# Fewer PE semaphore increments (per stage or per group of four tiles), with deeper weight and hidden rings in the AdaLN, linear-attention and sorted-MoE kernel

A Trainium2 kernel in raw Bass, reviewed for correctness before it was run.

## The reference

~~~python
import numpy as np
import jax
import jax.numpy as jnp
def _softmax(x, axis=-1):
    return jax.nn.softmax(x, axis=axis)
def _gelu(x):
    return jax.nn.gelu(x, approximate=True)
def _silu(x):
    return jax.nn.silu(x)
def _sigmoid(x):
    return jax.nn.sigmoid(x)
def _layernorm(x, axis=-1, eps=1e-05):
    m = jnp.mean(x, axis=axis, keepdims=True)
    v = jnp.var(x, axis=axis, keepdims=True)
    return (x - m) / jnp.sqrt(v + eps)
def _scatter_add(tgt, idx, src, axis=0):
    return tgt.at[idx].add(src)
def _segment_sum(src, seg, n):
    return jax.ops.segment_sum(src, seg, n)
kernel_name = 'mk_adaln_d1_jaxref_r8_420d3e'
def setup_inputs(seed: int=0):
    np.random.seed(seed)
    _w = jnp.asarray
    def _L0_attn_setup():
        import jax, jax.numpy as jnp
        import numpy as np
        B, S, D = (4, 512, 128)
        H = 8
        DK = D // H
        DV = D // H
        KLEPE = 5
        ROPE_BASE = 10000.0
        def rotate_half(x):
            x1, x2 = jnp.split(x, 2, axis=-1)
            return jnp.concatenate([-x2, x1], axis=-1)
        def rope_sin_cos(seq_len, dim):
            inv_freq = 1.0 / ROPE_BASE ** (jnp.arange(0, dim, 2, dtype=jnp.float32) / dim)
            freqs = jnp.arange(seq_len, dtype=jnp.float32)[:, None] * inv_freq[None, :]
            emb = jnp.concatenate([freqs, freqs], axis=-1)
            return (jnp.sin(emb), jnp.cos(emb))
        def mala_attn(q, k, v):
            sin, cos = rope_sin_cos(q.shape[1], q.shape[-1])
            sin, cos = (sin[None, :, None, :], cos[None, :, None, :])
            q = q * cos + rotate_half(q) * sin
            k = k * cos + rotate_half(k) * sin
            scale = q.shape[-1] ** (-0.5)
            seq_len = q.shape[1]
            kv = jnp.einsum('bshd,bshe->bhde', k, v)
            ksum = k.sum(axis=1)
            vsum = v.sum(axis=1)
            num = jnp.einsum('bshd,bhde->bshe', q, kv) * scale + vsum[:, None, :, :]
            den = jnp.einsum('bshd,bhd->bsh', q, ksum) * scale + seq_len
            return num / den[..., None]
        def lepe_conv(v, w, b):
            Bb, Ss = (v.shape[0], v.shape[1])
            x = v.transpose(0, 2, 3, 1).reshape(Bb, H * DV, Ss)
            y = jax.lax.conv_general_dilated(x, w, window_strides=(1,), padding=[(KLEPE // 2, KLEPE // 2)], dimension_numbers=('NCH', 'OIH', 'NCH'), feature_group_count=H * DV)
            y = y + b[None, :, None]
            return y.reshape(Bb, H, DV, Ss).transpose(0, 3, 1, 2)
        key = jax.random.key(seed)
        ks = jax.random.split(key, 8)
        w = 0.02
        return {'hidden_states': jax.random.normal(ks[0], (B, S, D), dtype=jnp.float32), 'Wq': jax.random.normal(ks[1], (D, D), dtype=jnp.float32) * w, 'Wk': jax.random.normal(ks[2], (D, D), dtype=jnp.float32) * w, 'Wv': jax.random.normal(ks[3], (D, D), dtype=jnp.float32) * w, 'Wg': jax.random.normal(ks[4], (D, D), dtype=jnp.float32) * w, 'Wo': jax.random.normal(ks[5], (D, D), dtype=jnp.float32) * w, 'lepe_w': jax.random.normal(ks[6], (D, 1, KLEPE), dtype=jnp.float32) * 0.1, 'lepe_b': jnp.zeros((D,), dtype=jnp.float32)}
    _L0_attn_in = _L0_attn_setup()
    def _L0_ffn_setup():
        import jax, jax.numpy as jnp
        import numpy as np
        B, S, D, H, E, K = (4, 256, 128, 256, 8, 2)
        TEMP = 5.0
        EPS = 1e-09
        key = jax.random.key(seed)
        k_x, k_wg, k_w1, k_w2 = jax.random.split(key, 4)
        scale = 0.02
        return {'x': jax.random.normal(k_x, (B, S, D), dtype=jnp.float32), 'Wg': jax.random.normal(k_wg, (D, E), dtype=jnp.float32) * scale, 'bg': jnp.zeros((E,), dtype=jnp.float32), 'W1': jax.random.normal(k_w1, (E, D, H), dtype=jnp.float32) * scale, 'b1': jnp.zeros((E, H), dtype=jnp.float32), 'W2': jax.random.normal(k_w2, (E, H, D), dtype=jnp.float32) * scale, 'b2': jnp.zeros((E, D), dtype=jnp.float32)}
    _L0_ffn_in = _L0_ffn_setup()
    _L0_c = _w((lambda *s: np.random.randn(*s).astype(np.float32) * 0.05)(8, 128))
    _L0_wmod = _w((lambda *s: np.random.randn(*s).astype(np.float32) * 0.05)(128, 6 * 128) * 128 ** (-0.5))
    _d = {'L0_attn_hidden_states': _L0_attn_in['hidden_states'], 'L0_attn_Wq': _L0_attn_in['Wq'], 'L0_attn_Wk': _L0_attn_in['Wk'], 'L0_attn_Wv': _L0_attn_in['Wv'], 'L0_attn_Wg': _L0_attn_in['Wg'], 'L0_attn_Wo': _L0_attn_in['Wo'], 'L0_attn_lepe_w': _L0_attn_in['lepe_w'], 'L0_attn_lepe_b': _L0_attn_in['lepe_b'], 'L0_ffn_Wg': _L0_ffn_in['Wg'], 'L0_ffn_bg': _L0_ffn_in['bg'], 'L0_ffn_W1': _L0_ffn_in['W1'], 'L0_ffn_b1': _L0_ffn_in['b1'], 'L0_ffn_W2': _L0_ffn_in['W2'], 'L0_ffn_b2': _L0_ffn_in['b2'], 'L0_c': _L0_c, 'L0_wmod': _L0_wmod}
    _x0 = _d['L0_attn_hidden_states']
    _d['L0_attn_hidden_states'] = jax.random.normal(jax.random.fold_in(jax.random.key(seed), 1), (8, 1024, 128), dtype=_x0.dtype)
    del _x0
    return _d
def reference(L0_attn_hidden_states, L0_attn_Wq, L0_attn_Wk, L0_attn_Wv, L0_attn_Wg, L0_attn_Wo, L0_attn_lepe_w, L0_attn_lepe_b, L0_ffn_Wg, L0_ffn_bg, L0_ffn_W1, L0_ffn_b1, L0_ffn_W2, L0_ffn_b2, L0_c, L0_wmod):
    def _L0_attn_ref(hidden_states, Wq, Wk, Wv, Wg, Wo, lepe_w, lepe_b):
        import jax, jax.numpy as jnp
        import numpy as np
        B, S, D = (4, 512, 128)
        H = 8
        DK = D // H
        DV = D // H
        KLEPE = 5
        ROPE_BASE = 10000.0
        def rotate_half(x):
            x1, x2 = jnp.split(x, 2, axis=-1)
            return jnp.concatenate([-x2, x1], axis=-1)
        def rope_sin_cos(seq_len, dim):
            inv_freq = 1.0 / ROPE_BASE ** (jnp.arange(0, dim, 2, dtype=jnp.float32) / dim)
            freqs = jnp.arange(seq_len, dtype=jnp.float32)[:, None] * inv_freq[None, :]
            emb = jnp.concatenate([freqs, freqs], axis=-1)
            return (jnp.sin(emb), jnp.cos(emb))
        def mala_attn(q, k, v):
            sin, cos = rope_sin_cos(q.shape[1], q.shape[-1])
            sin, cos = (sin[None, :, None, :], cos[None, :, None, :])
            q = q * cos + rotate_half(q) * sin
            k = k * cos + rotate_half(k) * sin
            scale = q.shape[-1] ** (-0.5)
            seq_len = q.shape[1]
            kv = jnp.einsum('bshd,bshe->bhde', k, v)
            ksum = k.sum(axis=1)
            vsum = v.sum(axis=1)
            num = jnp.einsum('bshd,bhde->bshe', q, kv) * scale + vsum[:, None, :, :]
            den = jnp.einsum('bshd,bhd->bsh', q, ksum) * scale + seq_len
            return num / den[..., None]
        def lepe_conv(v, w, b):
            Bb, Ss = (v.shape[0], v.shape[1])
            x = v.transpose(0, 2, 3, 1).reshape(Bb, H * DV, Ss)
            y = jax.lax.conv_general_dilated(x, w, window_strides=(1,), padding=[(KLEPE // 2, KLEPE // 2)], dimension_numbers=('NCH', 'OIH', 'NCH'), feature_group_count=H * DV)
            y = y + b[None, :, None]
            return y.reshape(Bb, H, DV, Ss).transpose(0, 3, 1, 2)
        Bb, Ss, _ = hidden_states.shape
        q = (hidden_states @ Wq.T).reshape(Bb, Ss, H, DK)
        k = (hidden_states @ Wk.T).reshape(Bb, Ss, H, DK)
        v = (hidden_states @ Wv.T).reshape(Bb, Ss, H, DV)
        o_gate = hidden_states @ Wg.T
        o = mala_attn(q, k, v) + lepe_conv(v, lepe_w, lepe_b)
        o = o.reshape(Bb, Ss, H * DV) * o_gate
        return o @ Wo.T
    def _L0_ffn_ref(x, Wg, bg, W1, b1, W2, b2):
        import jax, jax.numpy as jnp
        import numpy as np
        B, S, D, H, E, K = (4, 256, 128, 256, 8, 2)
        TEMP = 5.0
        EPS = 1e-09
        logits = jnp.einsum('bsd,de->bse', x, Wg) + bg
        probs = jax.nn.softmax(logits / TEMP, axis=-1)
        vals, idx = jax.lax.top_k(probs, K)
        onehot = jax.nn.one_hot(idx, E, dtype=x.dtype)
        mask = jnp.einsum('bske,bsk->bse', onehot, vals)
        gates = mask / (jnp.sum(mask, axis=-1, keepdims=True) + EPS)
        h = jax.nn.gelu(jnp.einsum('bsd,edh->besh', x, W1) + b1[None, :, None, :], approximate=False)
        out = jnp.einsum('besh,ehd->besd', h, W2) + b2[None, :, None, :]
        y = jnp.einsum('bse,besd->bsd', gates, out)
        return y
    x = L0_attn_hidden_states
    mod = (_silu(L0_c) @ L0_wmod).reshape(L0_c.shape[0], 6, 1, -1)
    sa, ca, ga, sb, cb, gb = (mod[:, 0], mod[:, 1], mod[:, 2], mod[:, 3], mod[:, 4], mod[:, 5])
    ga = (2 * (ga >= 0) - 1) * jnp.maximum(jnp.abs(ga), 0.25)
    gb = (2 * (gb >= 0) - 1) * jnp.maximum(jnp.abs(gb), 0.25)
    h = _layernorm(x, axis=-1) * (1 + ca) + sa
    x = x + ga * _L0_attn_ref(h, L0_attn_Wq, L0_attn_Wk, L0_attn_Wv, L0_attn_Wg, L0_attn_Wo, L0_attn_lepe_w, L0_attn_lepe_b)
    h = _layernorm(x, axis=-1) * (1 + cb) + sb
    x = x + gb * _L0_ffn_ref(h, L0_ffn_Wg, L0_ffn_bg, L0_ffn_W1, L0_ffn_b1, L0_ffn_W2, L0_ffn_b2)
    return x
_drawn_inputs = setup_inputs
def setup_inputs(seed=0):
    import zlib
    import numpy as np
    out = dict(_drawn_inputs(seed))
    spreads = {'L0_attn_lepe_b': (0.0, 0.8),
     'L0_ffn_bg': (0.0, 0.734),
     'L0_ffn_b1': (0.0, 0.8),
     'L0_ffn_b2': (0.0, 1.402)}
    factors = {'L0_attn_Wq': 8.0,
     'L0_attn_Wk': 8.0,
     'L0_attn_Wv': 8.0,
     'L0_attn_Wg': 8.0,
     'L0_attn_Wo': 8.0,
     'L0_attn_lepe_w': 8.0,
     'L0_ffn_Wg': 3.473,
     'L0_ffn_W1': 8.0,
     'L0_ffn_W2': 7.631,
     'L0_c': 2.993,
     'L0_wmod': 2.909}
    for name, (base, spread) in spreads.items():
        noise = np.random.default_rng([zlib.crc32(name.encode()), seed]).standard_normal(out[name].shape)
        drawn = base * np.exp(spread * noise) if base else spread * noise
        out[name] = jnp.asarray(drawn.astype(out[name].dtype))
    for name, factor in factors.items():
        out[name] = (out[name] * factor).astype(out[name].dtype)
    return out
~~~

## The kernel before

This version passed the check below.

Parts that the change does not touch are left out, as marked.

~~~python
from contextlib import ExitStack
import concourse.bass as bass
from concourse import mybir
F32 = mybir.dt.float32
F32R = mybir.dt.float32r
U32 = mybir.dt.uint32
I32 = mybir.dt.int32
ALU = mybir.AluOpType
ACT = mybir.ActivationFunctionType
AX_X = mybir.AxisListType.X
P = 128
B, S, D = 8, 1024, 128
HEADS, DK = 8, 16
TAPS = 5
PAD = TAPS // 2
E, HID = 8, 256
HH = HID // P
J = S // P
CH = 2
CT = S // CH
JC = CT // P
TOP = 2
TILES = (TOP * S + E * (P - 1)) // P
ROWS = TILES * P
GROUP = 4
GROUPS = -(-TILES // GROUP)
PAIRS = -(-TILES // 2)
WCOLS = 2 * HID + HH
TEMP = 5.0
EPS_GATE = 1e-9
EPS_LN = 1e-5
FAR = -3e38
BEGIN = [0, 164, 323, 482, 646, 807, 968, 1130]
BEGIN_EXPERTS = [0, 161, 323, 484, 646, 809, 991, 1151]
AT = {"load": -117, "zero": -35, "stat1_0": -84, "stat1_1": -76, "pow1": -55, "app1_0": -44, "app1_1": -37,
# ... lines 36 to 54 left out
EXPERTS = ("w", "xg", "xsT", "l1", "l2", "oev", "ost", "gat", "b2", "comb", "fin", "store")
BY_TICK = sorted((at + (BEGIN_EXPERTS if name.partition("_")[0] in EXPERTS else BEGIN)[b], b, k, name)
# ... lines 57 to 61 left out
USES = {"qkv": lambda n: [f"qkv_{2 * n}", f"qkv_{2 * n + 1}"], "vT": lambda n: ["vT_0", "vT_1"],
# ... lines 63 to 66 left out
BANKS = 3
ORDER = []
schedule(lambda b, kind, n: ORDER.extend((use, b) for use in USES[kind](n)) if kind in USES else None)
PLACE = {use: k for k, use in enumerate(ORDER)}
# ... lines 71 to 73 left out
def adaln_moe_kernel(nc, x, wqkvg, wo, wmod, c_t, lepe, w_route, b_route, w_all, b2, rope, consts, out):
    with ExitStack() as ctx:
        def sb(name, shape, dt=F32):
            return ctx.enter_context(nc.sbuf_tensor(name, shape, dt))
        def ps(name, shape):
            return ctx.enter_context(nc.psum_tensor(name, shape, F32))
        def sem(name):
            return ctx.enter_context(nc.semaphore(name))
        def dram(name, shape):
            return nc.dram_tensor(name, shape, F32, kind="Internal").ap()
        LAG = 5
        SORTS = 4
        wmod_f = sb("wmod_f", [P, 6 * D])
        wqkvg_f = sb("wqkvg_f", [P, 4 * D])
        wo_f = sb("wo_f", [P, D])
        cond, silu = sb("cond", [P, B]), sb("silu", [P, B])
# ... lines 90 to 99 left out
        before, every = sb("before", [P, P], F32R), sb("every", [P, P], F32R)
        zero = sb("zero", [P, GROUP * D])
        minus_half = sb("minus_half", [P, J])
        var_eps = [sb(f"var_eps{i}", [P, J]) for i in range(2)]
# ... lines 104 to 113 left out
        xn = sb("xn", [P, J, D])
        h1 = [sb(f"h1_{i}", [P, S]) for i in range(2)]
        qk_cos = [sb(f"qk_cos{i}", [P, 2, 2 * D]) for i in range(2)]
        qk_sin = [sb(f"qk_sin{i}", [P, 2, 2 * D]) for i in range(2)]
        qk = sb("qk", [P, J, 2 * D])
        v = sb("v", [P, J, D + 1])
        v_t = sb("v_t", [P, S + 2 * PAD])
        v_sums, v_sum = sb("v_sums", [P, CH]), sb("v_sum", [P, 1])
        kv_s, ksum_s = sb("kv_s", [P, D]), sb("ksum_s", [P, HEADS])
        q_t = sb("q_t", [P, S])
        den, rden = sb("den", [P, J * HEADS]), sb("rden", [P, J * HEADS])
        rden_x = sb("rden_x", [P, J * HEADS, DK])
        heads, conv = sb("heads", [P, S]), sb("conv", [P, S])
        x1 = [sb(f"x1_{i}", [P, J, D]) for i in range(LAG)]
        xn2 = [sb(f"xn2_{i}", [P, J, D]) for i in range(2)]
        h2_t = sb("h2_t", [P, S])
        logit, key = sb("logit", [P, J, E]), sb("key", [P, J, E])
        below, th, one_minus, inv_minus, root, power = (sb(n, [P, J * E + J]) for n in (
            "below", "th", "one_minus", "inv_minus", "root", "power"))
        top, key_top = sb("top", [P, J]), sb("key_top", [P, J])
        hot = sb("hot", [P, TOP, J * E])
        chosen = sb("chosen", [P, (J + 1) * E], F32R)
        z, total = sb("z", [P, J]), sb("total", [P, J])
        picked = sb("picked", [P, TOP, J * E])
        gates = sb("gates", [P, J, E])
        gates_t = [sb(f"gates_t{i}", [J * E, P]) for i in range(LAG)]
        gate2 = [sb(f"gate2_{i}", [P, TOP, J]) for i in range(LAG)]
        over = sb("over", [P, E, E])
        n_tiles, base, ends = sb("n_tiles", [P, E]), sb("base", [P, E]), sb("ends", [P, E])
        place = sb("place", [P, J * E])
        slots = [sb(f"slots{i}", [P, TOP * J], U32) for i in range(LAG)]
        past = sb("past", [1, TILES, E - 1])
        owner = [sb(f"owner{i}", [1, TILES], I32) for i in range(LAG)]
        x_sort = [dram(f"x_sort{i}", (ROWS, D)) for i in range(SORTS)]
        o_sort = [dram(f"o_sort{i}", (ROWS, D)) for i in range(2)]
        W_RING, XG_RING, XS_RING, HID_RING, O_RING = 8, 3, 2, 2, 2
        wbuf = [sb(f"wbuf{i}", [P, WCOLS]) for i in range(W_RING)]
        xg = [sb(f"xg{i}", [P, GROUP, D]) for i in range(XG_RING)]
        xs_t = [sb(f"xs_t{i}", [P, GROUP * P]) for i in range(XS_RING)]
        hid = [sb(f"hid{i}", [P, 2, HH, P]) for i in range(HID_RING)]
        o_s = [sb(f"o_s{i}", [P, GROUP, D]) for i in range(O_RING)]
        og = sb("og", [P, TOP, J, D])
        u = sb("u", [P, J, D])
        y = [sb(f"y{i}", [P, JC, D]) for i in range(CH)]
        bank = [ps(f"bank{i}", [P, 512]) for i in range(BANKS)]
        ps_x = ps("ps_x", [P, GROUP * P])
        ps_hid = [ps(f"ps_hid{i}", [P, 2, HH, P]) for i in range(2)]
        ps_o = ps("ps_o", [P, GROUP, D])
        ps_z = ps("ps_z", [P, 512])
        s_w = {k: sem(f"s_w_{k}") for k in ("mod", "attn", "ident", "small")}
        s_set, s_silu = sem("s_set"), sem("s_silu")
        s_mod_ps, s_mod, s_chain = sem("s_mod_ps"), sem("s_mod"), sem("s_chain")
        s_gab_dram, s_gab, s_wog = sem("s_gab_dram"), sem("s_gab"), sem("s_wog")
        s_zero = [sem(f"s_zero{i}") for i in range(SORTS)]
        s_tri = sem("s_tri")
        s_x = [sem(f"s_in{i}") for i in range(2)]
        s_stats, s_mv, s_veps, s_pw, s_rstd = ([sem(f"{n}{i}") for i in range(2)]
                                               for n in ("s_stats", "s_mv", "s_veps", "s_pw", "s_rstd"))
        s_xn, s_xT, s_h1 = sem("s_xn"), sem("s_xT"), sem("s_h1")
        s_qkv, s_rot, s_v, s_qk = sem("s_qkv"), sem("s_rot"), sem("s_v"), sem("s_qk")
        s_vT, s_vt, s_kv, s_kvs = sem("s_vT"), sem("s_vt"), sem("s_kv"), sem("s_kvs")
        s_qT, s_qt, s_den, s_rden = sem("s_qT"), sem("s_qt"), sem("s_den"), sem("s_rden")
        s_dens, s_rx, s_rT, s_nm = sem("s_dens"), sem("s_rx"), sem("s_rT"), sem("s_nm")
        s_num, s_attn, s_tap, s_conv = sem("s_num"), sem("s_attn"), sem("s_tap"), sem("s_conv")
        s_sum, s_gate = sem("s_sum"), sem("s_gate")
        s_ot, s_out, s_x1, s_xn2 = sem("s_ot"), sem("s_out"), sem("s_x1"), sem("s_xn2")
# ... lines 180 to 182 left out
        s_scat = [sem(f"s_scat{i}") for i in range(SORTS)]
        s_wb = [sem(f"s_wb{i}") for i in range(W_RING)]
        s_xg = [sem(f"s_xg{i}") for i in range(XG_RING)]
        s_xsT, s_xs, s_l1, s_gelu, s_l2, s_oe = (sem(n) for n in ("s_xsT", "s_xs", "s_l1", "s_gelu", "s_l2", "s_oe"))
        s_os = [sem(f"s_os{i}") for i in range(O_RING)]
        s_gat = [sem(f"s_gat{j}") for j in range(J)]
        s_b2, s_first, s_comb, s_fin = sem("s_b2"), sem("s_first"), sem("s_comb"), sem("s_fin")
        s_y = sem("s_y")
        s_store = [sem(f"s_store{c}") for c in range(CH)]
        ROUTE = 35
        SETS = 3
        READ = {"kv": [(s_kvs, 1, 1)], "den": [(s_dens, 1, 1)]}
# ... lines 195 to 203 left out
        for j in range(J):
            READ[f"qkv_{j}"] = [(s_v, J, j + 1)]
        READ["logit"], READ["prefix"], READ["gT"] = [(s_route, ROUTE, 1)], [(s_route, ROUTE, 29)], [(s_gt, 1, 1)]
        def of(use, b):
            return bank[PLACE[use, b] % BANKS]
        def nth(b, t):
            return b * TILES + t
        def group(b, g):
            return b * GROUPS + g
        def couple(b, h):
            return b * PAIRS + h
        def couple_tiles(n):
            return range(2 * n, min(2 * n + 2, TILES))
        def ring_count(k, ring):
            return 16 * (k // ring + 1)
        ctx.enter_context(nc.allow_low_precision(reason="whole numbers"))
        block = ctx.enter_context(nc.Block())
        @block.sync
        def _(sp):
            def stage(b, kind, n):
                if kind == "load":
                    if b >= 2:
                        sp.wait_ge(s_x1, CH * (b - 1))
                    sp.dma_start(xs[b % 2][:, :, :], x[b].rearrange("(j p) d -> p j d", p=P)).then_inc(s_x[b % 2], 16)
                elif kind == "zero" and b < SORTS:
                    for g in range(GROUPS):
                        first, last = g * GROUP, min((g + 1) * GROUP, TILES)
                        sp.dma_start(x_sort[b][first * P:last * P, :].rearrange("(t p) d -> p t d", p=P),
                                     zero[:, 0:(last - first) * D].rearrange("p (t d) -> p t d", d=D)).then_inc(s_zero[b], 16)
                elif kind == "w":
                    k = nth(b, n)
                    if n == 0:
                        sp.wait_ge(s_owner, b + 1)
                    if k >= W_RING:
                        old_b, old_t = divmod(k - W_RING, TILES)
                        sp.wait_ge(s_l2, couple(old_b, old_t // 2) + 1)
                    e = sp.value_load(owner[b % LAG][0:1, n:n + 1], min_val=0, max_val=E - 1)
                    sp.dma_start(wbuf[k % W_RING][:, :], w_all[bass.ds(e, 1)].rearrange("a p f -> (a p) f"))\
                        .then_inc(s_wb[k % W_RING], 16)
                elif kind == "xg":
                    k, first = group(b, n), n * GROUP
                    many = min(GROUP, TILES - first)
                    if n == 0:
                        sp.wait_ge(s_scat[b % SORTS], 16 * TOP * J * (b // SORTS + 1))
                    if k >= XG_RING:
                        sp.wait_ge(s_xsT, k - XG_RING + 1)
                    sp.dma_start(xg[k % XG_RING][:, 0:many, :],
                                 x_sort[b % SORTS][first * P:(first + many) * P, :].rearrange("(t p) d -> p t d", p=P))\
                        .then_inc(s_xg[k % XG_RING], 16)
                elif kind == "store":
                    sp.wait_ge(s_y, CH * b + n + 1)
                    sp.dma_start(out[b][n * CT:(n + 1) * CT].rearrange("(j p) d -> p j d", p=P), y[n][:, :, :])\
                        .then_inc(s_store[n], 16)
            sp.dma_start(wmod_f[:, :], wmod).then_inc(s_w["mod"], 16)
            stage(0, "load", 0)
            sp.dma_start(rope_f[:, :, :, :], rope).then_inc(s_w["small"], 16)
            sp.dma_start(wo_f[:, :], wo).then_inc(s_w["small"], 16)
            sp.dma_start(lepe_f[:, :], lepe).then_inc(s_w["small"], 16)
            sp.dma_start(wr_f[:, :], w_route).then_inc(s_w["small"], 16)
            sp.dma_start(br_f[:, :], b_route.partition_broadcast(P)).then_inc(s_w["small"], 16)
            sp.dma_start(b2_f[:, :], b2).then_inc(s_w["small"], 16)
            sp.wait_ge(s_mod, 3)
            sp.dma_start(gab_dram, gab_row[:, :]).then_inc(s_gab_dram, 16)
            sp.wait_ge(s_gab_dram, 16)
            sp.dma_start(gab[:, :, :], gab_dram.partition_broadcast(P)).then_inc(s_gab, 16)
            sp.wait_ge(s_set, SETS)
            schedule(lambda b, kind, n: None if (b, kind) == (0, "load") else stage(b, kind, n))
            sp.wait_ge(s_store[0], 16 * B)
            sp.wait_ge(s_store[1], 16 * B)
        @block.tensor
        def _(pe):
            def bank_free(use, b):
                old = owner_before(use, b)
                if old is not None:
                    for s_read, per, n in READ[old[0]]:
                        pe.wait_ge(s_read, old[1] * per + n)
            def stage(b, kind, n):
                i = b % 2
                if kind == "xT":
                    pe.wait_ge(s_xn, CH * b + n + 1)
                    bank_free(f"xT_{n}", b)
                    for j in range(JC):
                        last = pe.transpose(of(f"xT_{n}", b)[:, j * P:(j + 1) * P], xn[:, n * JC + j, :], ident)
                    last.then_inc(s_xT, 1)
                elif kind == "qkv":
                    if b == 0 and n == 0:
                        pe.wait_ge(s_w["attn"], 16)
                    if n % 2 == 0:
                        pe.wait_ge(s_h1, CH * b + n // 2 + 1)
                    for j in (2 * n, 2 * n + 1):
                        t = slice(j * P, (j + 1) * P)
                        bank_free(f"qkv_{j}", b)
                        pe.matmul(of(f"qkv_{j}", b)[:, 0:3 * D], h1[i][:, t], wqkvg_f[:, 0:3 * D], start=True, stop=True)\
                            .then_inc(s_qkv, 1)
                elif kind == "vT":
                    pe.wait_ge(s_v, J * (b + 1))
                    for c in range(CH):
                        bank_free(f"vT_{c}", b)
                        for j in range(JC):
                            last = pe.transpose(of(f"vT_{c}", b)[:, j * P:(j + 1) * P], v[:, c * JC + j, 0:D], ident)
                        last.then_inc(s_vT, 1)
                elif kind == "kv":
                    pe.wait_ge(s_qk, J // 2 * (b + 1))
                    bank_free("kv", b)
                    for j in range(J):
                        last = pe.matmul(of("kv", b)[:, 0:D + 1], qk[:, j, D:2 * D], v[:, j, :], start=(j == 0),
                                         stop=(j == J - 1))
                    last.then_inc(s_kv, 1)
                elif kind == "qT":
                    pe.wait_ge(s_qk, J // 2 * (b + 1))
                    for c in range(CH):
                        bank_free(f"qT_{c}", b)
                        for j in range(JC):
                            last = pe.transpose(of(f"qT_{c}", b)[:, j * P:(j + 1) * P], qk[:, c * JC + j, 0:D], ident)
                        last.then_inc(s_qT, 1)
                elif kind == "den":
                    pe.wait_ge(s_kvs, b + 1)
                    pe.wait_ge(s_qt, CH * (b + 1))
                    bank_free("den", b)
                    for j in range(J):
                        last = pe.matmul(of("den", b)[:, j * HEADS:(j + 1) * HEADS], q_t[:, j * P:(j + 1) * P],
                                         ksum_s[:, :], start=True, stop=True)
                    last.then_inc(s_den, 1)
                elif kind == "dn":
                    t = slice(n * CT, (n + 1) * CT)
                    bank_free(f"num_{n}", b)
                    pe.matmul(of(f"num_{n}", b)[:, :], kv_s[:, :], q_t[:, t], start=True, stop=True).then_inc(s_nm, 1)
                    pe.wait_ge(s_rx, CH * b + n + 1)
                    bank_free(f"rden_{n}", b)
                    for j in range(JC):
                        k = (n * JC + j) * HEADS
                        last = pe.transpose(of(f"rden_{n}", b)[:, j * P:(j + 1) * P],
                                            rden_x[:, k:k + HEADS, :].rearrange("p h d -> p (h d)"), ident)
                    last.then_inc(s_rT, 1)
                elif kind == "gate":
                    bank_free(f"gate_{n}", b)
                    pe.matmul(of(f"gate_{n}", b)[:, :], wqkvg_f[:, 3 * D:], h1[i][:, n * CT:(n + 1) * CT], start=True,
                              stop=True).then_inc(s_gate, 1)
                elif kind == "out":
                    if b == 0 and n == 0:
                        pe.wait_ge(s_wog, 1)
                    pe.wait_ge(s_ot, CH * b + n + 1)
                    bank_free(f"out_{n}", b)
                    for j in range(JC):
                        t = n * JC + j
                        last = pe.matmul(of(f"out_{n}", b)[:, j * P:(j + 1) * P], heads[:, t * P:(t + 1) * P], wo_g[:, b, :],
                                         start=True, stop=True)
                    last.then_inc(s_out, 1)
                elif kind == "x1T":
# ... lines 353 to 357 left out
                elif kind == "logit":
# ... lines 359 to 362 left out
                    for j in range(J):
                        last = pe.matmul(of("logit", b)[:, j * E:(j + 1) * E], h2_t[:, j * P:(j + 1) * P], wr_f[:, :],
                                         start=True, stop=True)
                    last.then_inc(s_lg, 1)
                elif kind == "prefix":
# ... lines 368 to 371 left out
                    pos = of("prefix", b)[:, 0:(J + 1) * E]
                    pe.matmul(pos, before[:, :], chosen[:, :], start=True, stop=False)
                    for k in range(1, J + 1):
                        last = pe.matmul(pos[:, k * E:], every[:, :], chosen[:, 0:(J + 1 - k) * E], start=False,
# ... lines 376 to 381 left out
                elif kind == "xsT":
                    k = group(b, n)
                    pe.wait_ge(s_xg[k % XG_RING], ring_count(k, XG_RING))
                    if k >= 1:
                        pe.wait_ge(s_xs, k)
                    for t in range(min(GROUP, TILES - n * GROUP)):
                        last = pe.transpose(ps_x[:, t * P:(t + 1) * P], xg[k % XG_RING][:, t, :], ident)
                    last.then_inc(s_xsT, 1)
                elif kind == "l1":
                    k, g = couple(b, n), group(b, 2 * n // GROUP)
                    pe.wait_ge(s_xs, g + 1)
                    if k >= 2:
                        pe.wait_ge(s_gelu, k - 1)
                    for m in couple_tiles(n):
                        w = nth(b, m)
                        pe.wait_ge(s_wb[w % W_RING], ring_count(w, W_RING))
                        t = slice(m % GROUP * P, (m % GROUP + 1) * P)
                        for h in range(HH):
                            last = pe.matmul(ps_hid[k % 2][:, m % 2, h, :], wbuf[w % W_RING][:, h * P:(h + 1) * P],
                                             xs_t[g % XS_RING][:, t], start=True, stop=True)
                    last.then_inc(s_l1, 1)
                elif kind == "l2":
                    k, g = couple(b, n), group(b, 2 * n // GROUP)
                    pe.wait_ge(s_gelu, k + 1)
                    if g >= 1:
                        pe.wait_ge(s_oe, g)
                    for m in couple_tiles(n):
                        w = nth(b, m)
                        for h in range(HH):
                            last = pe.matmul(ps_o[:, m % GROUP, :], hid[k % HID_RING][:, m % 2, h, :],
                                             wbuf[w % W_RING][:, HID + h * D:HID + (h + 1) * D], start=(h == 0),
                                             stop=(h == HH - 1))
                    last.then_inc(s_l2, 1)
                elif kind == "b2":
                    pe.wait_ge(s_gt, b + 1)
                    if 2 * b + n >= 1:
                        pe.wait_ge(s_comb, J * b + n * JC)
                    pe.matmul(ps_z[:, :], gates_t[b % LAG][:, :], b2_f[:, n * CT:(n + 1) * CT], start=True, stop=True)\
                        .then_inc(s_b2, 1)
            pe.wait_ge(s_w["mod"], 32)
            pe.wait_ge(s_silu, 1)
            for m in range(6):
                pe.matmul(ps_z[:, m * B:(m + 1) * B], wmod_f[:, m * D:(m + 1) * D], silu[:, :], start=True, stop=True)
            for k, m in enumerate((2, 5)):
                last = pe.matmul(ps_hid[0][0:B, 0, k, :], silu[:, :], wmod_f[:, m * D:(m + 1) * D], start=True, stop=True)
            last.then_inc(s_mod_ps, 1)
            pe.wait_ge(s_w["ident"], 16)
            pe.wait_ge(s_mod, 3)
            schedule(stage)
        @block.scalar
        def _(act):
            def normalise(b, n, dst, src, c, done):
                act.wait_ge(s_rstd[n], b + 1)
                for j in range(c * JC, (c + 1) * JC):
                    last = act.activation(dst[:, j, :], src[:, j, :], ACT.Identity, bias=shift[n][:, j:j + 1],
                                          scale=rstd[n][:, j:j + 1])
                last.then_inc(done, 1)
            def stage(b, kind, n):
                i = b % 2
                if kind == "app1":
                    if b >= 1:
                        act.wait_ge(s_xT, CH * (b - 1) + n + 1)
                    normalise(b, 0, xn, xs[i], n, s_xn)
                elif kind == "app2":
                    if b >= 2 and n == 0:
                        act.wait_ge(s_scat[(b - 2) % SORTS], 16 * TOP * J * ((b - 2) // SORTS + 1))
                    normalise(b, 1, xn2[i], x1[b % LAG], n, s_xn2)
                elif kind == "xT":
                    t = slice(n * CT, (n + 1) * CT)
                    act.wait_ge(s_xT, CH * b + n + 1)
                    if b >= 2 and n == 0:
                        act.wait_ge(s_gate, CH * (b - 1))
                    act.activation(h1[i][:, t], of(f"xT_{n}", b)[:, :], ACT.Identity, bias=mod[:, 0, b:b + 1],
                                   scale=mod[:, 1, b:b + 1]).then_inc(s_h1, 1)
                elif kind == "qkv":
                    for j in (2 * n, 2 * n + 1):
                        act.wait_ge(s_rot, J * b + j + 1)
                        act.activation(v[:, j, 0:D], of(f"qkv_{j}", b)[:, 2 * D:3 * D], ACT.Copy).then_inc(s_v, 1)
                elif kind == "vT":
                    if b == 0:
                        act.wait_ge(s_w["small"], 6 * 16)
                    else:
                        act.wait_ge(s_sum, CH * b)
                    for c in range(CH):
                        act.wait_ge(s_vT, CH * b + c + 1)
                        act.activation(v_t[:, PAD + c * CT:PAD + (c + 1) * CT], of(f"vT_{c}", b)[:, :], ACT.Identity,
                                       accum_out=v_sums[:, c:c + 1]).then_inc(s_vt, 1)
                    for c in range(CH):
                        act.activation(conv[:, c * CT:(c + 1) * CT], of(f"vT_{c}", b)[:, :], ACT.Identity,
                                       bias=lepe_f[:, TAPS:TAPS + 1], scale=lepe_f[:, PAD:PAD + 1]).then_inc(s_tap, 1)
                elif kind == "qT":
                    for c in range(CH):
                        act.wait_ge(s_qT, CH * b + c + 1)
                        act.activation(q_t[:, c * CT:(c + 1) * CT], of(f"qT_{c}", b)[:, :], ACT.Copy).then_inc(s_qt, 1)
                elif kind == "den":
                    act.wait_ge(s_rden, b + 1)
                    for c in range(CH):
                        h = slice(c * JC * HEADS, (c + 1) * JC * HEADS)
                        act.activation(rden_x[:, h, :], rden[:, h].unsqueeze(2).to_broadcast([P, JC * HEADS, DK]), ACT.Copy)\
                            .then_inc(s_rx, 1)
                elif kind == "dn":
                    act.wait_ge(s_nm, CH * b + n + 1)
                    if n == 0:
                        act.wait_ge(s_kvs, b + 1)
                        if b >= 1:
                            act.wait_ge(s_out, CH * b)
                    act.activation(heads[:, n * CT:(n + 1) * CT], of(f"num_{n}", b)[:, :], ACT.Identity, bias=v_sum[:, 0:1])\
                        .then_inc(s_num, 1)
                elif kind == "x1T":
                    act.wait_ge(s_x1T, CH * b + n + 1)
                    act.activation(h2_t[:, n * CT:(n + 1) * CT], of(f"x1T_{n}", b)[:, :], ACT.Identity,
                                   bias=mod[:, 3, b:b + 1], scale=mod[:, 4, b:b + 1]).then_inc(s_h2, 1)
                elif kind == "choose":
                    act.wait_ge(s_route, ROUTE * b + 8)
                    act.activation(th[:, :], below[:, :], ACT.Tanh, scale=0.25 / TEMP).then_inc(s_th, 1)
                elif kind == "gT":
                    act.wait_ge(s_gT, b + 1)
                    if b >= LAG:
                        act.wait_ge(s_b2, CH * (b - LAG + 1))
                    act.activation(gates_t[b % LAG][:, :], of("gT", b)[0:J * E, 0:P], ACT.Copy).then_inc(s_gt, 1)
                elif kind == "xsT":
                    k, many = group(b, n), min(GROUP, TILES - n * GROUP)
                    act.wait_ge(s_xsT, k + 1)
                    if k >= XS_RING:
                        old_b, old_g = divmod(k - XS_RING, GROUPS)
                        act.wait_ge(s_l1, couple(old_b, min(PAIRS, (old_g + 1) * GROUP // 2)))
                    act.activation(xs_t[k % XS_RING][:, 0:many * P], ps_x[:, 0:many * P], ACT.Identity,
                                   bias=mod[:, 3, b:b + 1], scale=mod[:, 4, b:b + 1]).then_inc(s_xs, 1)
                elif kind == "l1":
                    k = couple(b, n)
                    act.wait_ge(s_l1, k + 1)
                    if k >= HID_RING:
                        act.wait_ge(s_l2, k - HID_RING + 1)
                    for m in couple_tiles(n):
                        w = wbuf[nth(b, m) % W_RING]
                        for h in range(HH):
                            last = act.activation(hid[k % HID_RING][:, m % 2, h, :], ps_hid[k % 2][:, m % 2, h, :],
                                                  ACT.Gelu, bias=w[:, 2 * HID + h:2 * HID + h + 1])
                    last.then_inc(s_gelu, 1)
                elif kind == "oev":
                    k, many = group(b, n), min(GROUP, TILES - n * GROUP)
                    act.wait_ge(s_l2, couple(b, min(PAIRS, (n + 1) * GROUP // 2)))
                    if k >= O_RING:
                        act.wait_ge(s_os[k % O_RING], ring_count(k - O_RING, O_RING))
                    act.activation(o_s[k % O_RING][:, 0:many, :], ps_o[:, 0:many, :], ACT.Copy).then_inc(s_oe, 1)
                elif kind == "ost":
                    k, first = group(b, n), n * GROUP
                    many = min(GROUP, TILES - first)
                    if b >= 2 and n == 0:
                        act.wait_ge(s_comb, J * (b - 1))
                    act.wait_ge(s_oe, k + 1)
                    act.dma_start(o_sort[b % 2][first * P:(first + many) * P, :].rearrange("(t p) d -> p t d", p=P),
                                 o_s[k % O_RING][:, 0:many, :]).then_inc(s_os[k % O_RING], 16)
            act.dma_start(cond[:, :], c_t).then_inc(s_w["mod"], 16)
            act.dma_start(consts_f[:, :], consts).then_inc(s_w["ident"], 16)
            act.dma_start(wqkvg_f[:, :], wqkvg).then_inc(s_w["attn"], 16)
            act.wait_ge(s_w["mod"], 32)
            act.activation(silu[:, :], cond[:, :], ACT.Silu).then_inc(s_silu, 1)
            act.wait_ge(s_w["ident"], 16)
            act.activation(before[:, :], consts_f[:, 2 * P:3 * P], ACT.Copy)
            act.activation(every[:, :], consts_f[:, 3 * P:4 * P], ACT.Copy).then_inc(s_tri, 1)
            act.wait_ge(s_mod, 3)
            act.wait_ge(s_set, SETS)
            schedule(stage)
        @block.gpsimd
        def _(pool):
            def deviation(b, n):
                if b == 0 and n == 0:
                    pool.wait_ge(s_set, SETS)
                if b >= 1:
                    pool.wait_ge((s_xn, s_xn2)[n], CH * b)
                pool.wait_ge(s_veps[n], b + 1)
# ... lines 554 to 556 left out
            def stage(b, kind, n):
# ... lines 558 to 567 left out
                elif kind == "scat":
                    if n == 0:
# ... lines 570 to 572 left out
                        else:
                            pool.wait_ge(s_xsT, group(b - SORTS + 1, 0))
                    for k in range(TOP):
                        at = slots[b % LAG][:, k * J + n:k * J + n + 1]
                        pool.indirect_dma_start(x_sort[b % SORTS], bass.IndirectOffsetOnAxis(ap=at, axis=0), xn2[i][:, n, :],
                                                None).then_inc(s_scat[b % SORTS], 16)
                elif kind == "gat":
                    if n == 0:
                        for r in range(O_RING):
                            pool.wait_ge(s_os[r], 16 * len(range(r, group(b + 1, 0), O_RING)))
                    if b >= 1:
                        pool.wait_ge(s_comb, J * (b - 1) + n + 1)
# ... lines 585 to 590 left out
        def _(dve):
# ... lines 592 to 653 left out
            def put(b):
# ... lines 655 to 670 left out
                                              AX_X, ALU.add))
                dve.sem_inc(s_slot, 1)
                step(b, 32, dve.tensor_tensor(ends[:, :], base[:, :], n_tiles[:, :], ALU.add))
                step(b, 33, dve.tensor_tensor(past[:, :, :], tile_ids.unsqueeze(2).to_broadcast([1, TILES, E - 1]),
                                              ends[0:1, 0:E - 1].unsqueeze(1).to_broadcast([1, TILES, E - 1]), ALU.is_ge))
                if b >= LAG:
                    k = nth(b - LAG + 1, 0) - 1
                    dve.wait_ge(s_wb[k % W_RING], ring_count(k, W_RING))
                step(b, 34, dve.tensor_reduce(owner[b % LAG][:, :], past[:, :, :], AX_X, ALU.add))
                dve.sem_inc(s_owner, 1)
                step(b, 35, dve.memset(scratch[:, :], 0.0))
            def sides(ap):
                return ap.rearrange("p (q h m) -> p q h m", q=2, h=2)
            def convolve(b, n):
                k = n + (n >= PAD)
                if n > 0:
                    dve.wait_ge(s_conv, (TAPS - 1) * b + n)
                dve.scalar_tensor_tensor(conv[:, :], v_t[:, k:k + S], lepe_f[:, k:k + 1], conv[:, :], ALU.mult, ALU.add)\
                    .then_inc(s_conv, 1)
            def stage(b, kind, n):
                i = b % 2
                half = slice(n * JC, (n + 1) * JC)
                if kind == "stat1":
                    if n == 0:
                        dve.wait_ge(s_x[i], 16 * (b // 2 + 1))
                    statistics(b, 0, xs[i], n)
                elif kind == "qkv":
                    if b == 0 and n == 0:
                        dve.wait_ge(s_w["small"], 6 * 16)
                    for j in (2 * n, 2 * n + 1):
                        dve.wait_ge(s_qkv, J * b + j + 1)
                        src = of(f"qkv_{j}", b)[:, 0:2 * D]
                        cos, sin = (rope_f[:, k, j, :].unsqueeze(1).to_broadcast([P, 2, D]) for k in range(2))
                        dve.tensor_tensor(qk_cos[n % 2][:, j % 2, :].rearrange("p (q d) -> p q d", q=2),
                                          src.rearrange("p (q d) -> p q d", q=2), cos, ALU.mult)
                        dve.tensor_tensor(sides(qk_sin[n % 2][:, j % 2, :]), sides(src)[:, :, ::-1, :],
                                          sin.rearrange("p q (h m) -> p q h m", h=2), ALU.mult).then_inc(s_rot, 1)
                    dve.wait_ge(s_rot, J * b + 2 * n + 2)
                    dve.tensor_tensor(qk[:, 2 * n:2 * n + 2, :], qk_cos[n % 2][:, :, :], qk_sin[n % 2][:, :, :], ALU.add)\
                        .then_inc(s_qk, 1)
                elif kind == "kv":
                    dve.wait_ge(s_vt, CH * (b + 1))
                    dve.tensor_tensor(v_sum[:, :], v_sums[:, 0:1], v_sums[:, 1:2], ALU.add)
                    dve.wait_ge(s_kv, b + 1)
                    src = of("kv", b)
                    dve.tensor_tensor(kv_s[:, :], src[:, 0:D], head_mask, ALU.mult)
                    dve.tensor_scalar(ksum_s[:, :], head_mask[:, ::DK], src[:, D:D + 1], None, ALU.mult).then_inc(s_kvs, 1)
                elif kind == "den":
                    dve.wait_ge(s_den, b + 1)
                    dve.tensor_scalar(den[:, :], of("den", b)[:, 0:J * HEADS], float(S), None, ALU.add).then_inc(s_dens, 1)
                    dve.wait_ge(s_dens, b + 1)
                    dve.reciprocal(rden[:, :], den[:, :]).then_inc(s_rden, 1)
                elif kind == "dn":
                    t = slice(n * CT, (n + 1) * CT)
                    dve.wait_ge(s_num, CH * b + n + 1)
                    dve.wait_ge(s_rT, CH * b + n + 1)
                    dve.tensor_tensor(heads[:, t], heads[:, t], of(f"rden_{n}", b)[:, :], ALU.mult).then_inc(s_attn, 1)
                    if n == 0:
                        dve.wait_ge(s_conv, (TAPS - 1) * (b + 1))
                    dve.wait_ge(s_attn, CH * b + n + 1)
                    dve.tensor_tensor(heads[:, t], heads[:, t], conv[:, t], ALU.add).then_inc(s_sum, 1)
# ... lines 732 to 794 left out
_OUT = (B, S, D)
def kernel(**inputs):
# ... lines 797 to 808 left out
    cos, sin = (np.tile(f(angle), (1, HEADS)) for f in (np.cos, np.sin))
# ... lines 810 to 812 left out
    of_row = np.tile(np.repeat(np.arange(HEADS), DK // 2), 2)
    of_col = np.arange(P) // DK
    rows = lambda v: np.tile(np.asarray(v, np.float32).reshape(1, -1), (P, 1))
# ... lines 816 to 839 left out
    aps = {k: nc.dram_tensor(f"in_{k}", v.shape, mybir.dt.from_np(v.dtype), kind="ExternalInput").ap()
           for k, v in arrays.items()}
    out = nc.dram_tensor("out", _OUT, F32, kind="ExternalOutput").ap()
# ... lines 843 to 846 left out
~~~

## The change

The change cuts the number of semaphore increments that the PE posts. The qkv, vT and qT stages signal once per stage instead of once per bank, and the second expert layer signals once per group of four tiles instead of once per pair. To keep the coarser signal from stalling producers, the weight ring grows from 8 to 10 slots and the hidden ring from 2 to 4. Every wait on the four semaphores is restated in the new units.

~~~diff
--- before.py
+++ after.py
@@ -145,9 +145,9 @@
         past = sb("past", [1, TILES, E - 1])
         owner = [sb(f"owner{i}", [1, TILES], I32) for i in range(LAG)]
         x_sort = [dram(f"x_sort{i}", (ROWS, D)) for i in range(SORTS)]
         o_sort = [dram(f"o_sort{i}", (ROWS, D)) for i in range(2)]
-        W_RING, XG_RING, XS_RING, HID_RING, O_RING = 8, 3, 2, 2, 2
+        W_RING, XG_RING, XS_RING, HID_RING, O_RING = 10, 3, 2, 4, 2
         wbuf = [sb(f"wbuf{i}", [P, WCOLS]) for i in range(W_RING)]
         xg = [sb(f"xg{i}", [P, GROUP, D]) for i in range(XG_RING)]
         xs_t = [sb(f"xs_t{i}", [P, GROUP * P]) for i in range(XS_RING)]
         hid = [sb(f"hid{i}", [P, 2, HH, P]) for i in range(HID_RING)]
@@ -235,9 +235,9 @@
                     if n == 0:
                         sp.wait_ge(s_owner, b + 1)
                     if k >= W_RING:
                         old_b, old_t = divmod(k - W_RING, TILES)
-                        sp.wait_ge(s_l2, couple(old_b, old_t // 2) + 1)
+                        sp.wait_ge(s_l2, group(old_b, old_t // GROUP) + 1)
                     e = sp.value_load(owner[b % LAG][0:1, n:n + 1], min_val=0, max_val=E - 1)
                     sp.dma_start(wbuf[k % W_RING][:, :], w_all[bass.ds(e, 1)].rearrange("a p f -> (a p) f"))\
                         .then_inc(s_wb[k % W_RING], 16)
                 elif kind == "xg":
@@ -292,17 +292,17 @@
                         pe.wait_ge(s_h1, CH * b + n // 2 + 1)
                     for j in (2 * n, 2 * n + 1):
                         t = slice(j * P, (j + 1) * P)
                         bank_free(f"qkv_{j}", b)
-                        pe.matmul(of(f"qkv_{j}", b)[:, 0:3 * D], h1[i][:, t], wqkvg_f[:, 0:3 * D], start=True, stop=True)\
-                            .then_inc(s_qkv, 1)
+                        last = pe.matmul(of(f"qkv_{j}", b)[:, 0:3 * D], h1[i][:, t], wqkvg_f[:, 0:3 * D], start=True, stop=True)
+                    last.then_inc(s_qkv, 1)
                 elif kind == "vT":
                     pe.wait_ge(s_v, J * (b + 1))
                     for c in range(CH):
                         bank_free(f"vT_{c}", b)
                         for j in range(JC):
                             last = pe.transpose(of(f"vT_{c}", b)[:, j * P:(j + 1) * P], v[:, c * JC + j, 0:D], ident)
-                        last.then_inc(s_vT, 1)
+                    last.then_inc(s_vT, 1)
                 elif kind == "kv":
                     pe.wait_ge(s_qk, J // 2 * (b + 1))
                     bank_free("kv", b)
                     for j in range(J):
@@ -314,9 +314,9 @@
                     for c in range(CH):
                         bank_free(f"qT_{c}", b)
                         for j in range(JC):
                             last = pe.transpose(of(f"qT_{c}", b)[:, j * P:(j + 1) * P], qk[:, c * JC + j, 0:D], ident)
-                        last.then_inc(s_qT, 1)
+                    last.then_inc(s_qT, 1)
                 elif kind == "den":
                     pe.wait_ge(s_kvs, b + 1)
                     pe.wait_ge(s_qt, CH * (b + 1))
                     bank_free("den", b)
@@ -410,9 +410,10 @@
                         for h in range(HH):
                             last = pe.matmul(ps_o[:, m % GROUP, :], hid[k % HID_RING][:, m % 2, h, :],
                                              wbuf[w % W_RING][:, HID + h * D:HID + (h + 1) * D], start=(h == 0),
                                              stop=(h == HH - 1))
-                    last.then_inc(s_l2, 1)
+                    if n % 2 or n == PAIRS - 1:
+                        last.then_inc(s_l2, 1)
                 elif kind == "b2":
                     pe.wait_ge(s_gt, b + 1)
                     if 2 * b + n >= 1:
                         pe.wait_ge(s_comb, J * b + n * JC)
@@ -462,17 +463,17 @@
                         act.wait_ge(s_w["small"], 6 * 16)
                     else:
                         act.wait_ge(s_sum, CH * b)
                     for c in range(CH):
-                        act.wait_ge(s_vT, CH * b + c + 1)
+                        act.wait_ge(s_vT, b + 1)
                         act.activation(v_t[:, PAD + c * CT:PAD + (c + 1) * CT], of(f"vT_{c}", b)[:, :], ACT.Identity,
                                        accum_out=v_sums[:, c:c + 1]).then_inc(s_vt, 1)
                     for c in range(CH):
                         act.activation(conv[:, c * CT:(c + 1) * CT], of(f"vT_{c}", b)[:, :], ACT.Identity,
                                        bias=lepe_f[:, TAPS:TAPS + 1], scale=lepe_f[:, PAD:PAD + 1]).then_inc(s_tap, 1)
                 elif kind == "qT":
                     for c in range(CH):
-                        act.wait_ge(s_qT, CH * b + c + 1)
+                        act.wait_ge(s_qT, b + 1)
                         act.activation(q_t[:, c * CT:(c + 1) * CT], of(f"qT_{c}", b)[:, :], ACT.Copy).then_inc(s_qt, 1)
                 elif kind == "den":
                     act.wait_ge(s_rden, b + 1)
                     for c in range(CH):
@@ -510,18 +511,18 @@
                 elif kind == "l1":
                     k = couple(b, n)
                     act.wait_ge(s_l1, k + 1)
                     if k >= HID_RING:
-                        act.wait_ge(s_l2, k - HID_RING + 1)
+                        act.wait_ge(s_l2, (k - HID_RING) // 2 + 1)
                     for m in couple_tiles(n):
                         w = wbuf[nth(b, m) % W_RING]
                         for h in range(HH):
                             last = act.activation(hid[k % HID_RING][:, m % 2, h, :], ps_hid[k % 2][:, m % 2, h, :],
                                                   ACT.Gelu, bias=w[:, 2 * HID + h:2 * HID + h + 1])
                     last.then_inc(s_gelu, 1)
                 elif kind == "oev":
                     k, many = group(b, n), min(GROUP, TILES - n * GROUP)
-                    act.wait_ge(s_l2, couple(b, min(PAIRS, (n + 1) * GROUP // 2)))
+                    act.wait_ge(s_l2, group(b, n) + 1)
                     if k >= O_RING:
                         act.wait_ge(s_os[k % O_RING], ring_count(k - O_RING, O_RING))
                     act.activation(o_s[k % O_RING][:, 0:many, :], ps_o[:, 0:many, :], ACT.Copy).then_inc(s_oe, 1)
                 elif kind == "ost":
@@ -697,9 +698,9 @@
                 elif kind == "qkv":
                     if b == 0 and n == 0:
                         dve.wait_ge(s_w["small"], 6 * 16)
                     for j in (2 * n, 2 * n + 1):
-                        dve.wait_ge(s_qkv, J * b + j + 1)
+                        dve.wait_ge(s_qkv, J // 2 * b + j // 2 + 1)
                         src = of(f"qkv_{j}", b)[:, 0:2 * D]
                         cos, sin = (rope_f[:, k, j, :].unsqueeze(1).to_broadcast([P, 2, D]) for k in range(2))
                         dve.tensor_tensor(qk_cos[n % 2][:, j % 2, :].rearrange("p (q d) -> p q d", q=2),
                                           src.rearrange("p (q d) -> p q d", q=2), cos, ALU.mult)
~~~

## The check

The check is the build for the chip, then a run in the instruction-level simulator with its race detector on. The run must end, and the outputs must be finite and agree with the reference within bounds. The ways it can end:

A. it passes
B. a data race: two accesses to the same memory (SBUF, PSUM or DRAM) that nothing orders, a PSUM bank conflict among them
C. a semaphore race: a wait that different increments can meet, or an increment or clear that is not ordered with a wait and can change what the wait sees
D. deadlock or hang: instructions wait on each other for ever, whether the build finds the cycle, the simulator stops, or the run times out
E. NaN or inf turns up in an output or on the way
F. wrong values: finite, but they differ from the reference by more than the check allows
G. a read of memory that was never written or still holds another tile's data, or an access out of bounds
H. the build refuses the kernel: no space, an operand or instruction that the hardware rules do not allow, or a check of the builder such as low-precision accumulation
I. the chip stops the program with an error

## The review, before the run

Constants: TILES = 3064 // 128 = 23, GROUPS = 6, PAIRS = 12. The last group holds tiles 20 to 22, and couple 11 holds tile 22 alone.

**s_l2 count.** `if n % 2 or n == PAIRS - 1` fires at n = 1, 3, 5, 7, 9, 11. That is six per batch, equal to GROUPS, so `group(b, g) + 1` means group g of batch b is done. Because PAIRS is even, global couple k lies in global group k // 2.

**hid ring.** ACT writes `hid[k % 4]` after `s_l2 >= (k - HID_RING) // 2 + 1`. For k = 4 and k = 5 that is 1, which covers couples 0 and 1. For k = 12 it is 5, which covers couples 8 and 9. The last reader, couple k-4, is always included. The furthest couple awaited is k-3, where the old code awaited k-2, so no stronger wait appears.

**ps_hid.** It stays a ring of two, guarded by `pe.wait_ge(s_gelu, k - 1)`; it does not rely on s_l2.

**wbuf ring.** SP overwrites the slot of tile k-10 after that tile's whole group has finished l2. l2 follows `s_gelu`, so ACT's bias read from `wbuf` is also over.
- Deadlock: let t = k-10. If t % 4 = 0, the group ends at t+3, the end of the couple the old code awaited for tile k-8.
- If t % 4 = 1, it ends at t+2, again the old couple, except t = 21, which ends at tile 22, before the old couple. Other residues end earlier.
- t = 20 ends at tile 22, again the same as before. The wait is never stronger than the old one.

**s_wb.** Load k+10 is issued only after PE waited for load k, so two loads never share a semaphore in flight. DVE's wait before rewriting `owner` uses `k % W_RING` and `ring_count(k, W_RING)`, so it follows the new ring size.

**ps_o.** `oev` waits for `group(b, n) + 1`, the same point as before. The next group's l2 waits for `s_oe >= g`.

**qkv.** There are four increments per batch. DVE waits for `J // 2 * b + j // 2 + 1` = 4b + n + 1 for both j. One increment on the second matmul covers both banks because matmuls complete in program order (the Trainium skill, "TensorE: Matmul & The Clock Gate"). The passing code already relied on this: `l1` has waits between its tiles and one increment, and the modulation matmuls write `ps_z` and `ps_hid[0]` under one increment.

**vT and qT.** There is one increment per batch, and ACT waits for `b + 1` for both halves. `s_vt`, `s_tap` and `s_qt` keep their counts, so the visible `READ` and DVE waits still hold.

**Self-wait through the banks.** The two uses of a stage are adjacent in ORDER and BANKS is 3. The second use's previous owner is therefore two places before the first use, not the first use itself. Delaying the first half's signal cannot make PE wait on itself. The old consumer stages also could not finish before that owner was released.

**Implied orderings.** `v`, `qk` and `q_t` are rewritten after signals that now come later in PE order, so the protection is at least as strong.

**Space.** SBUF grows by 2 × 2056 + 2 × 2048 = 8208 bytes per partition. Adding up the allocations, with guesses for the hidden lines, gives about 201,000 bytes against roughly 212,992 usable (208 KiB, the Trainium skill, "SBUF — State Buffer"). PSUM stays at eight banks, and two extra semaphores leave the total below the 256 on the core, of which some are reserved.

**Numerics, initialisation.** Arithmetic is unchanged. Every hid and wbuf slot is written before it is read, including the one-tile couple 11.

The place of least trust is SBUF space, since some allocations are not shown. After it comes any wait in the hidden lines that still counts s_l2, s_qkv, s_vT or s_qT in old units. The visible consumers of each are complete, so that is unlikely.

Chances: A 88%, B 2%, C 1%, D 3%, E 0.5%, F 1%, G 0.5%, H 4%, I 0%.

Forecast: A

## The result

The version passed the check. It also gave the right result on a Trainium2 chip.

## Which parts matter

Each of these was run through the same check:

- the change without its part at lines 239 to 297 (from `sp.wait_ge(s_l2, couple(old_b, old_t // 2) + 1)`) of the kernel before: failed with a data race ("PsumBankConflict: PSUM bank conflict (core 0): DVE READ(bank0) and the earlier PE WRITE(bank0) both use PSUM bank 0, partitions 0-31, and nothing orders them: the earlier instruction is PE instruction #18 and engine DVE is only synchronized with PE instructions through #17. Two engines may not access one 2048-byte PSUM bank within the same 32-partition quadrant at the same time, reads included and whether or not their bytes overlap (here partitions 0-127 on PE and 0-127 on DVE): the bank is one single-ported RAM per partition and the hardware does not ar")
- the change without its part at lines 304 to 318 (from `last.then_inc(s_vT, 1)`) of the kernel before: failed with a data race ("PsumBankConflict: PSUM bank conflict (core 0): Activation READ(bank2) and the earlier PE WRITE(bank2) both use PSUM bank 2, partitions 0-31, and nothing orders them: the earlier instruction is PE instruction #32 and engine Activation is only synchronized with PE instructions through #28. Two engines may not access one 2048-byte PSUM bank within the same 32-partition quadrant at the same time, reads included and whether or not their bytes overlap (here partitions 0-127 on PE and 0-127 on Activation): the bank is one single-ported RAM per partition and the")
- the change without its part at lines 414 to 466 (from `last.then_inc(s_l2, 1)`) of the kernel before: deadlocked ("DeadlockException: Deadlock detected! / simulate(): machine quiescent with 32 timeline(s) still parked — deadlock: /   core 0 I-3060: parked on DeviceAcquire { device: Engine { engine: PE, component: WAIT_STAGE }, role: OTHER, parts: DeviceParts { mask: 65535, mode: 0 } }")

## Why

The change replaces four signals by coarser ones, and each wait on them that is printed has been rewritten in the new unit. Three partial reversions failed, so the pairing of increment and wait is load-bearing. Each run undid more than one line, and the first failure decides only one of them.

**qkv.** PE now posts s_qkv once for two matmuls, and DVE waits for `J // 2 * b + j // 2 + 1`, which is 4b + n + 1 for both j. The increment sits on the second matmul; the Trainium skill, "TensorE: Matmul & The Clock Gate", says matmuls finish in program order, so it covers both banks.

The first run put back one increment per bank and kept the new wait. For j = 1 in batch 0 the wait is then 1, which qkv_0 alone meets. The tool reported a bank conflict between DVE and a PE write one instruction beyond those DVE had synchronised with.

That run also restored the SP wait in couple units. Tile 18 would then wait for `couple(0, 4) + 1` = 5 groups, the fifth being tiles 16 to 19, which include tile 18 itself. That would deadlock, but the conflict came first; alone it is not run.

**vT and qT.** Each posts once per batch, after eight transposes, and ACT waits for `b + 1` for both halves. The second run put the increment back on each half, so the first half's increment met the wait for the second. ACT was synchronised through #28 while the conflicting write was #32, a gap of four, equal to JC. The pair fits vT_0 and vT_1 if numbering starts at 1 and counts only the eight modulation, eight xT, eight qkv and eight vT operations, in that order. The stage table is left out, so this fits but is not proved.

The third run kept one s_vT increment but restored `act.wait_ge(s_vT, CH * b + c + 1)`. In batch 0, c = 1 waits for 2. The only increment of that batch is PE's first; the next is in PE's vT stage of batch 1. ACT therefore stops before the second `s_vt`, DVE stops no later than kv at `dve.wait_ge(s_vt, CH * (b + 1))`, and PE stops no later than `pe.wait_ge(s_kvs, b + 1)` of batch 0 if its den stage precedes vT of batch 1, as the order in the table would have to show. The run also posted s_l2 twelve times per batch. Extra increments release waits early, so they do not explain the deadlock.

**s_l2.** Six increments per batch match GROUPS, and PAIRS = 12 is even, so global couple k lies in group k // 2. ACT's `(k - HID_RING) // 2 + 1` therefore covers couple k-4, the last reader of `hid[k % 4]`. Without the `+ 1` that wait would no longer cover couple k-4 by itself (not run). A race need not follow: the old waits, which passed, force l2 of couple k-4 before l1 of couple k in PE's order, so ACT's wait on `s_l1` orders the pair too. For weights, `group(old_b, old_t // GROUP) + 1` covers every l2 reader of the tile, and l2 follows `s_gelu`, so the bias read is over too.

**Banks.** Delaying the first half's signal would make PE wait on itself if the second half reused the first's bank. With BANKS = 3 and adjacent uses it does not. With one bank it would deadlock (not run).

**Not settled.** No run isolates the s_l2 waits, the ring sizes or the qT pair. Speed is not shown. SBUF space is settled by the build accepting the kernel.

## On a chip

The result also came out right on a Trainium2 chip, so no wrong value is left open for that run. Neither pass proves every timing: the Trainium skill, "PSUM — Partial Sum Buffer", says the hardware does not arbitrate a bank conflict, so safety rests on semaphore waits such as those traced above.

## The review in hindsight

The forecast was right. Two steps decided it: the check that every printed wait on s_qkv, s_vT, s_qT and s_l2 is in the new unit, and the "Self-wait through the banks" paragraph, which closed one way in which a later first-half signal could stop PE. The partial runs bear out the unit check for qkv and vT: mixing old and new units gave a race in one direction and a deadlock in the other.

The weight-ring arithmetic by residue of t also stands when recounted: the group that contains tile k-10 never ends after the couple that contains tile k-8. The weakest step was space, where the review summed visible allocations with guesses for the rest. It said so and gave H 4%; the build then accepted the kernel. No real flaw in the argument shows.

## What to carry to other kernels

When a signal is made coarser, change the increment and every wait on it together. If the two are in different units, a wait that counts too few increments can let an access run early, here a bank conflict, and a wait that counts too many can deadlock, as the partial runs show. Also check that the producer, before its now later increment, does not wait for a consumer that needs that increment.
